# A change to a kernel

A Trainium2 kernel in Tile. Each change is traced through the code before it is run; then its result is given, and at the end why.

## The inputs

From the reference program:

~~~python
kernel_name = 'mk_adj_preln_d4_adj_64_1af81e'
~~~

The reference program's inputs, by name, type and shape:

~~~text
x: float32 [4096, 64]
adj: float32 [4096, 4096]
L0_gnn_r: float32 [1]
L0_gnn_w_att: float32 [128, 1]
L0_gnn_b_att: float32 [1]
L1_gnn_W: float32 [128, 64]
L1_gnn_b: float32 [64]
L2_gnn_W: float32 [2, 128, 64]
L3_gnn_weight: float32 [64, 64]
L3_gnn_bias: float32 [64]
~~~

## The kernel

This version passes the check below. Parts that the changes do not touch are left out, as marked.

~~~python
from contextlib import ExitStack
import concourse.bass as bass
import concourse.tile as tile
from concourse import mybir
from concourse._compat import with_exitstack
F32 = mybir.dt.float32
BF16 = mybir.dt.bfloat16
FP8 = mybir.dt.float8e4
I16 = mybir.dt.int16
I32 = mybir.dt.int32
U32 = mybir.dt.uint32
AF = mybir.ActivationFunctionType
ALU = mybir.AluOpType
AX = mybir.AxisListType
P = 128
N = 4096
D = 64
NCH = N // P
QW = 1024
NQ = N // QW
NB = QW // 512
QCH = QW // P
GC = 2
# ... lines 24 to 33 left out
UNIT = 2.0**7
UNIT_F = 2.0**23
NW = N // 16
NS = 4
LB = 4
NV = 24
NO = 4
# ... lines 41 to 46 stand in the diff
    V, S, G, T = nc.vector, nc.scalar, nc.gpsimd, nc.tensor
    keep = ctx.enter_context(tc.tile_pool(name="keep", bufs=1))
    adjp = ctx.enter_context(tc.tile_pool(name="adjp", bufs=3))
    psum = ctx.enter_context(tc.tile_pool(name="psum", bufs=1, space=bass.MemoryType.PSUM))
    def mm_bank(name):
        return psum.tile([P, 512], F32, tag="mm", bufs=4, name=name)
    def acc_banks(q, name):
        return [psum.tile([P, 512], F32, tag=f"acc{NB * (q % 2) + b}", name=f"{name}{q}_{b}") for b in range(NB)]
    def load_adj(q, g, name):
        t = adjp.tile([P, GC, QW], F32, tag="adj", name=f"{name}_adj{q}_{g}")
# ... lines 57 to 76 left out
    b1_t = keep.tile([P, D], F32, name="b1_t")
    nc.scalar.dma_start(b1_t, b1[None, :].to_broadcast([P, D]))
# ... lines 79 to 83 left out
    V.tensor_scalar(ident, diff, 0.0, None, op0=ALU.is_equal)
# ... lines 85 to 103 left out
    def layernorm_relu(pool, h, name):
# ... lines 105 to 114 left out
        _, inv = root(pool, var, NCH, name)
        V.tensor_mul(cen, cen, over_d(inv))
        V.tensor_scalar_max(h, cen, 0.0)
    def transpose_rows(dst, src, cols, name):
        for m in range(NCH // 4):
            pt = mm_bank(f"{name}_t{m}")
            for k in range(4):
                T.transpose(pt[:cols, k * P : (k + 1) * P], src[:, 4 * m + k, :], ident)
            if m % 2:
                V.tensor_copy(dst[:, m * 512 : (m + 1) * 512], pt[:cols, :])
            else:
                S.copy(dst[:, m * 512 : (m + 1) * 512], pt[:cols, :])
    def adj_product(stat, cols, name, done):
        for q in range(NQ):
            acc = acc_banks(q, name)
            for g in range(NG):
                a = load_adj(q, g, name)
                for c in range(GC):
                    n = g * GC + c
                    for b in range(NB):
                        T.matmul(
                            acc[b][:cols, :], stat[:, n, :cols], a[:, c, b * 512 : (b + 1) * 512],
                            start=(n == 0), stop=(n == NCH - 1),
                        )
            done(q, acc)
    with tc.tile_pool(name="l0", bufs=1) as l0:
# ... lines 141 to 159 left out
        V.tensor_scalar(kap_t, c_t, MIN_NORM, T_SMALL2, op0=ALU.mult, op1=ALU.max)
# ... lines 161 to 163 left out
        with tc.tile_pool(name="l0s", bufs=1) as l0s:
# ... lines 165 to 174 left out
            tn, _ = root(l0s, pn, NCH, "pn")
# ... lines 176 to 183 left out
            S.activation(lb, y1, AF.Ln, scale=-1.0, bias=two_t)
# ... lines 185 to 213 left out
        def work(tag, name, **kw):
            return l0w.tile([P, GC, QW], F32, tag=tag, name=name, **kw)
        def stage1(q, g, st):
            st["w"] = load_adj(q, g, "l0")
            den, gap = work("t1", f"den{q}_{g}"), work("t2", f"gap{q}_{g}")
            pr, y, e = work("t3", f"pr{q}_{g}"), work("t4", f"y{q}_{g}"), work("t5", f"e{q}_{g}")
            st.update(den=den, gap=gap, pr=pr, y=y, e=e)
            for c in range(GC):
                n = g * GC + c
                for b in range(NB):
                    i0 = q * QW + b * 512
                    pd = mm_bank(f"pd{q}_{n}_{b}")
                    T.matmul(pd, lden[:, n * P : (n + 1) * P], rhs[: D + 2, i0 : i0 + 512], start=True, stop=True)
                    pg = mm_bank(f"pg{q}_{n}_{b}")
                    T.matmul(pg, ldis[:, n * P : (n + 1) * P], rhs[: D + 2, i0 : i0 + 512], start=True, stop=True)
                    at = (slice(None), c, slice(b * 512, (b + 1) * 512))
                    V.tensor_scalar_max(den[at], pd, MIN_NORM)
                    V.scalar_tensor_tensor(gap[at], den[at], kap_t, pg, op0=ALU.mult, op1=ALU.max)
                G.tensor_mul(pr[:, c, :], gap[:, c, :], den[:, c, :])
                S.activation(y[:, c, :], pr[:, c, :], AF.Abs_reciprocal_sqrt, bias=floor[:, n : n + 1])
# ... lines 234 to 243 left out
        def stage3(q, g, st, left_bc, acc):
            sig = work("sg", f"sg{q}_{g}", bufs=1)
            for c in range(GC):
                y1, la, lb = (st[k][:, c, :] for k in ("den", "pr", "e"))
                S.activation(la, y1, AF.Ln)
                S.activation(lb, y1, AF.Ln, scale=-1.0, bias=two_t)
            for c in range(GC):
                n = g * GC + c
                S.activation(sig[:, c, :], left_bc, AF.Sigmoid, bias=right[:, n : n + 1])
# ... lines 253 to 266 left out
        def finish(q, acc):
            vt = l0w.tile([D + 1, QW], F32, tag="vt", bufs=1, name=f"vt{q}")
            for b in range(NB):
                S.copy(vt[:, b * 512 : (b + 1) * 512], acc[b][: D + 1, :])
            for m in range(QCH // 4):
                pt = mm_bank(f"vut{q}_{m}").rearrange("p (k d) -> p k d", k=4)
                for k in range(4):
                    col = (4 * m + k) * P
                    T.transpose(pt[:, k, : D + 1], vt[:, col : col + P], ident[: D + 1, : D + 1])
                n = q * QCH + 4 * m
                S.copy(vu[:, n : n + 4, :], pt[:, :, : D + 1])
        steps = [(q, g) for q in range(NQ) for g in range(NG)]
        state, lefts, accs = {}, {}, {}
        with tc.tile_pool(name="l0w", bufs=2) as l0w:
            for k in range(len(steps) + 1):
                if k < len(steps):
                    q, g = steps[k]
                    if g == 0:
                        lefts[q] = l0w.tile([P, QW], F32, tag="left", name=f"left{q}")
                        for b in range(NB):
                            i0 = q * QW + b * 512
                            pb = mm_bank(f"pl{q}_{b}")
                            T.matmul(pb, sel, rhs[:, i0 : i0 + 512], start=True, stop=True)
                            V.tensor_copy(lefts[q][:, b * 512 : (b + 1) * 512], pb)
                    state[k] = {}
                    stage1(q, g, state[k])
                if k > 0:
# ... lines 294 to 296 left out
                    stage3(q, g, state.pop(k - 1), lefts[q], accs[q])
                    if g == NG - 1:
                        finish(q, accs[q])
                if k < len(steps):
                    stage2(*steps[k], state[k])
        with tc.tile_pool(name="l0e", bufs=1) as l0e:
# ... lines 303 to 344 left out
            _, ien = root(l0e, a, NCH, "en")
# ... lines 346 to 350 left out
    lw = ctx.enter_context(tc.tile_pool(name="lw", bufs=2))
# ... lines 352 to 354 left out
    layernorm_relu(ls, ha[:, :, :D], "ln1")
# ... lines 356 to 359 left out
    def l1_done(q, acc):
# ... lines 361 to 363 left out
        for b in range(NB):
            at = slice(b * 512, (b + 1) * 512)
            i0 = q * QW + b * 512
            V.tensor_add(ag[:D, at], acc[b][:D, :], h_t[:, i0 : i0 + 512])
            S.copy(ag[D : D + 1, at], acc[b][D : D + 1, :])
# ... lines 369 to 375 left out
        for m in range(QCH // 4):
            pz = mm_bank(f"pz1_{q}_{m}").rearrange("p (k s e) -> p k s e", k=4, s=2)
# ... lines 378 to 385 left out
        V.tensor_add(z, z, along_d(b1_t, QCH))
# ... lines 387 to 392 left out
        _, inr = root(lw, nr, QCH, f"nr{q}")
# ... lines 394 to 396 left out
    adj_product(ha, D + 1, "l1", l1_done)
    cur = lp.tile([P, NCH, D], F32, tag="h", name="h2")
    layernorm_relu(ls, cur, "ln2")
    for hop in range(2):
# ... lines 401 to 403 left out
        def l2_done(q, acc, hop=hop, cur_t=cur_t, nxt=nxt):
            ag = lw.tile([D + 1, QW], F32, tag="ag", name=f"ag2_{hop}_{q}")
            for b in range(NB):
                V.tensor_copy(ag[:D, b * 512 : (b + 1) * 512], acc[b][:D, :])
            pz = mm_bank(f"pz2_{hop}_{q}").rearrange("p (k e) -> p k e", k=QCH)
# ... lines 409 to 414 left out
            if nxt is not None:
# ... lines 416 to 442 left out
    for q in range(NQ):
        acc = acc_banks(q, "l3")
        cnt = [mm_bank(f"cnt{q}_{b}") for b in range(NB)]
        pend = None
        def product(item):
            n, wt = item
            for b in range(NB):
                T.matmul(
                    acc[b][:D, :], supp[:, n, :], wt[:, b * 512 : (b + 1) * 512],
                    start=(n == NCH - 1), stop=(n == 0),
                )
        for g in reversed(range(NG)):
            a = load_adj(q, g, "l3")
            mask = lw.tile([P, GC, QW], BF16, tag="mask", name=f"mask{q}_{g}")
            V.tensor_scalar(mask, a, 0.0, None, op0=ALU.not_equal)
            for c in reversed(range(GC)):
                n = g * GC + c
                first, last = n == NCH - 1, n == 0
                wt = lw.tile([P, QW], F32, tag="wt", bufs=3, name=f"wt{q}_{n}")
                for b in range(NB):
                    T.matmul(
                        cnt[b], tri, mask[:, c, b * 512 : (b + 1) * 512],
                        start=first, stop=last, skip_group_check=True,
                    )
                if pend is not None:
                    product(pend)
# ... lines 469 to 479 left out
        product(pend)
# ... lines 481 to 490 left out
def neighbours(ctx, tc, x_in, x, sh, adj_t, adj8, a8, over):
    nc = tc.nc
    V, S, G, T = nc.vector, nc.scalar, nc.gpsimd, nc.tensor
    l0 = ctx.enter_context(tc.tile_pool(name="l0", bufs=1))
    l0w = ctx.enter_context(tc.tile_pool(name="l0w", bufs=2))
    l0e = ctx.enter_context(tc.tile_pool(name="l0e", bufs=1))
    strm = ctx.enter_context(tc.tile_pool(name="strm", bufs=3))
    dram = ctx.enter_context(tc.tile_pool(name="dram0", bufs=1, space=bass.MemoryType.DRAM))
    psum = ctx.enter_context(tc.tile_pool(name="psum0", bufs=1, space=bass.MemoryType.PSUM))
    def block(name):
        return l0w.tile([P, 8, D], F32, tag="block", bufs=4, name=name)
    def load(b, v):
        a = strm.tile([P, 4, 512], F32, tag="a", name=f"a0_{b}_{v}")
# ... lines 504 to 510 left out
    io = l0.tile([P, 512], F32, name="io")
    G.iota(io, pattern=[[1, 512]], base=1, channel_multiplier=0, allow_small_or_imprecise_dtypes=True)
    noff = l0.tile([P, LB, 16], F32, name="noff")
    G.iota(
        noff, pattern=[[2 * N, LB], [0, 16]], base=1 - 127 * NCH, channel_multiplier=0,
# ... lines 516 to 525 left out
    V.tensor_scalar(pr_i, pidx, 15, None, op0=ALU.bitwise_and)
    V.tensor_scalar(pc_i, pidx, 4, None, op0=ALU.logical_shift_right)
    V.tensor_scalar_add(pc_f, pc_i, 1.0)
    V.tensor_scalar(cc, io[:, :8], pc_f, None, op0=ALU.is_equal)
    V.tensor_scalar(pr_i, pr_i, 127 + 8, None, op0=ALU.add)
    V.tensor_scalar(pr_i, pr_i, 23, None, op0=ALU.logical_shift_left)
# ... lines 532 to 534 left out
    V.tensor_scalar(pr_i, pidx, 7, 5, op0=ALU.bitwise_and, op1=ALU.logical_shift_left)
    V.tensor_scalar(pc_i, pidx, 3, None, op0=ALU.logical_shift_right)
# ... lines 537 to 539 left out
    V.tensor_scalar_add(io128, io[:, :P], -1.0)
    before = l0.tile([P, P], BF16, name="before")
    V.tensor_scalar(before, sh.diff, 0.0, None, op0=ALU.is_gt)
# ... lines 543 to 553 left out
    V.tensor_scalar(kap_t, c_t, MIN_NORM, T_SMALL2, op0=ALU.mult, op1=ALU.max)
# ... lines 555 to 568 left out
        V.scalar_tensor_tensor(y, e, 5.0, y, op0=ALU.add, op1=ALU.mult)
# ... lines 570 to 573 left out
    def drain(gen):
        try:
            while True:
                next(gen)
        except StopIteration as end:
            return end.value
# ... lines 580 to 592 left out
    def row_stage(beside):
        st, var, right, left = row("st"), row("var"), row("right"), row("left")
        cens = []
        for m in range(NQ):
            beside()
            V.tensor_reduce(st[:, rows_of(m)], x[:, rows_of(m), :], AX.X, ALU.add)
            V.tensor_scalar_mul(st[:, rows_of(m)], st[:, rows_of(m)], 1.0 / D)
            cen, sq = l0w.tile([P, 8, D], F32, tag="cen", bufs=4, name=f"cen{m}"), block(f"sq{m}")
# ... lines 601 to 603 left out
            cens.append(cen)
        V.tensor_scalar(var, var, 1.0 / D, LN_EPS, op0=ALU.mult, op1=ALU.add)
        _, inv = sh.root(l0, var, NCH, "ln0")
        for m in range(NQ):
            beside()
# ... lines 609 to 620 left out
        V.tensor_scalar(tcl, tcl, rc_t, T_MAX, op0=ALU.mult, op1=ALU.min)
        V.tensor_scalar_add(y1, tcl, 1.0)
        S.activation(la, y1, AF.Ln)
        S.activation(lb, y1, AF.Ln, scale=-1.0, bias=two_t)
        V.tensor_scalar(iv, iv, irc_t, 0.5, op0=ALU.mult, op1=ALU.mult)
# ... lines 626 to 630 left out
        for m in range(NQ):
# ... lines 632 to 636 left out
        V.tensor_mul(left, left, la)
        V.tensor_scalar_add(tab[:, :, D + 4], left, sh.batt_t)
        nc.scalar.dma_start(rows_d[1:, :].rearrange("(p n) w -> p n w", p=P), tab)
    def row_rest():
        V.tensor_scalar(beta, x2, negc_t, 1.0, op0=ALU.mult, op1=ALU.add)
        V.tensor_scalar_max(clipb, beta, MIN_NORM)
    keys = {}
# ... lines 644 to 650 stand in the diff
            a = load(b, at)
            if b < EARLY:
                S.copy(a8[b][:, 4 * at : 4 * at + 4, :], a, saturate=False)
            else:
                f8 = strm.tile([P, 4, 512], FP8, tag="f8", name=f"f8_{b}_{at}")
                S.copy(f8, a, saturate=False)
                nc.scalar.dma_start(adj8[b][:, 4 * at : 4 * at + 4, :], f8.bitcast(BF16))
# ... lines 658 to 665 left out
        kt = l0w.tile([P, 512], F32, tag="kt", name=f"kt{u}")
        S.activation(kt, pk, AF.Identity, bias=num[:, part : part + 1])
        for k in range(LB):
            T.transpose(
                keys[b][k // 2][:, k % 2, part * P : part * P + P], kt[:, k * P : (k + 1) * P], sh.ident
            )
        yield
    flags = l0.tile([P, NR, 4], F32, name="flags")
    V.memset(flags, 0.0)
    idx = [l0.tile([P, LB, NS], U32, name=f"idx{b}") for b in range(NR)]
    ovx = [l0.tile([P, NO], U32, name=f"ovx{b}") for b in range(NR)]
    own = [l0.tile([P, NO], U32, name=f"own{b}") for b in range(NR)]
    rows_at = [l0.tile([P, NO], F32, name=f"rows_at{b}") for b in range(NR)]
    turned = [0]
    def lists(nb):
        def tile_(tag, shape, dt=F32):
            return l0e.tile([P] + shape, dt, tag=tag, name=f"{tag}_{nb}")
        k16 = tile_("k16", [LB, 16])
        scr = tile_("scr", [NW])
        for k in range(LB):
            kk = keys[nb][k // 2][:, k % 2, :]
# ... lines 687 to 690 left out
        turned[0] = nb + 1
        V.tensor_reduce(flags[:, nb, 0:1], k16[:, :, 15], AX.X, ALU.max)
        V.tensor_scalar(flags[:, nb, 0:1], flags[:, nb, 0:1], 256.0, None, op0=ALU.is_ge)
        yield 0.3
        ki, wi = tile_("ki", [LB, 16], I32), tile_("wi", [LB, 16], I32)
        wf, vf = tile_("wf", [LB, 16]), tile_("vf", [LB, 16])
        V.tensor_copy(ki, k16)
        V.tensor_scalar(wi, ki, NW - NCH, 4, op0=ALU.bitwise_and, op1=ALU.logical_shift_left)
# ... lines 699 to 702 left out
        V.tensor_scalar(wi, ki, 8, None, op0=ALU.logical_shift_right)
        V.tensor_copy(vf, wi)
        yield 0.8
        cand = tile_("cand", [LB, 3, 16])
# ... lines 707 to 713 left out
        V.tensor_reduce(flags[:, nb, 1:2], vf, AX.XY, ALU.max)
        j8 = tile_("j8", [LB, 8])
        for k in range(LB):
            V.max(j8[:, k, :], cand[:, k].rearrange("p l w -> p (l w)"))
            if k % 2:
                yield 0.4
        ji = tile_("ji", [LB, NS], I32)
        V.tensor_copy(ji, j8[:, :, :NS])
# ... lines 722 to 728 stand in the diff
        V.tensor_mul(rem, rem, cr)
        yield 0.8
        ov, om = tile_("ov", [NV]), tile_("om", [NV])
        rf = rem.rearrange("p k w -> p (k w)")
        for v in range(0, NV, 8):
            V.max(ov[:, v : v + 8], rf)
            if v + 8 < NV:
                V.match_replace(rf, ov[:, v : v + 8], rf, 0.0)
            yield 0.7
        cnt, cnb, at0 = tile_("cnt", [1]), tile_("cnb", [1], BF16), tile_("at0", [1])
        mv = tile_("mv", [2 * NV + 2], BF16)
# ... lines 740 to 746 stand in the diff
        V.tensor_copy(mv[:, 2 * NV + 1 :], p_f)
        V.tensor_copy(flags[:, nb, 2:3], ov[:, NV - 1 : NV])
        yield 1.5
        bi, end = tile_("bi", [1], I32), tile_("end", [1])
        from_, mine = tile_("from", [512], BF16), tile_("mine", [512], BF16)
        V.tensor_copy(at0, pb[:, :1])
        V.tensor_scalar(from_, io, at0, None, op0=ALU.is_gt)
        V.tensor_add(end, at0, cnt)
        V.scalar_tensor_tensor(mine, io, end, from_, op0=ALU.is_le, op1=ALU.mult)
        yield 1.4
        V.tensor_copy(bi, at0)
# ... lines 758 to 764 stand in the diff
        yield 0.7
        got, ei, ti = tile_("got", [NO, 2]), tile_("ei", [NO], I32), tile_("ti", [NO], I32)
        tf, ef, rw = tile_("tf", [NO]), tile_("ef", [NO]), rows_at[nb]
        its, num2 = tile_("its", [NO, NV]), tile_("num2", [NO, 2, NV])
        V.tensor_copy(got, pe[:, :, 2 * NV :])
        V.tensor_scalar(ti, got[:, :, 0], -1.0, p_f, op0=ALU.mult, op1=ALU.add)
        V.tensor_scalar(ti, ti, P - 1, None, op0=ALU.bitwise_and)
        V.tensor_copy(tf, ti)
        yield 0.7
        V.tensor_tensor(its, io128[:, None, :NV].to_broadcast([P, NO, NV]), bc(tf, NV), op=ALU.is_equal)
        V.tensor_mul(
            num2, pe[:, :, : 2 * NV].rearrange("p c (t s) -> p c t s", t=2),
            its[:, :, None, :].to_broadcast([P, NO, 2, NV]),
# ... lines 778 to 780 left out
        yield 1.3
        V.tensor_scalar(ti, ei, 2 * N - 1, None, op0=ALU.bitwise_and)
        V.tensor_scalar_min(ovx[nb], ti, N)
        V.tensor_scalar(ti, ei, 13, None, op0=ALU.logical_shift_right)
        V.tensor_scalar(ef, tf, 0.0, None, op0=ALU.is_gt)
        V.scalar_tensor_tensor(rw, got[:, :, 1], float(NCH), ti, op0=ALU.mult, op1=ALU.add)
        V.scalar_tensor_tensor(rw, rw, float(1 + LB * nb), ef, op0=ALU.add, op1=ALU.mult)
# ... lines 788 to 793 stand in the diff
    NE = LB * NS + NO
    es, hi, s_e, x2e, lfe = {}, {}, {}, {}, {}
    def fetch(dst, at):
        G.indirect_dma_start(
            out=dst, out_offset=None, in_=rows_d, in_offset=bass.IndirectOffsetOnAxis(ap=at, axis=0)
        )
    def gather_slots(nb):
        g, q = divmod(nb, 2)
        if q == 0:
            es[g] = l0w.tile([P, 2, NE, TW], F32, tag="es", name=f"es{g}")
            hi[g] = l0w.tile([P, 2, NO, TW], F32, tag="hi", name=f"hi{g}")
        for k in range(LB):
            for s in range(NS):
                fetch(es[g][:, q, k * NS + s, :], idx[nb][:, k, s : s + 1])
    def gather_packed(nb):
        g, q = divmod(nb, 2)
        for c in range(NO):
            fetch(es[g][:, q, LB * NS + c, :], ovx[nb][:, c : c + 1])
        for c in range(NO):
            fetch(hi[g][:, q, c, :], own[nb][:, c : c + 1])
    def chunk(nb):
        g, q = divmod(nb, 2)
        tiles = slice(LB * nb, LB * nb + LB)
        if q == 0:
            s_e[g] = l0w.tile([P, 2, NE], F32, tag="s_e", name=f"s_e{g}")
            x2e[g] = l0w.tile([P, 2, NE], F32, tag="x2e", name=f"x2e{g}")
            lfe[g] = l0w.tile([P, 2, NE], F32, tag="lfe", name=f"lfe{g}")
        ns = LB * NS
        pd = l0e.tile([P, NE, D], F32, tag="pd", name=f"pd{nb}")
        e, own_ = es[g][:, q], hi[g][:, q]
        V.tensor_mul(
            pd[:, :ns, :].rearrange("p (k s) d -> p k s d", k=LB),
            e[:, :ns, :D].rearrange("p (k s) d -> p k s d", k=LB),
            h[:, tiles, None, :].to_broadcast([P, LB, NS, D]),
        )
        for dst, col in ((x2e, D + 1), (lfe, D + 4)):
            S.copy(
                dst[g][:, q, :ns].rearrange("p (k s) -> p k s", k=LB),
                tab[:, tiles, col : col + 1].to_broadcast([P, LB, NS]),
            )
            S.copy(dst[g][:, q, ns:], own_[:, :, col])
        yield 1.2
        V.tensor_mul(pd[:, ns:, :], e[:, ns:, :D], own_[:, :, :D])
        V.tensor_reduce(s_e[g][:, q, :], pd, AX.X, ALU.add)
        yield 1.9
    def weights(se, e_g, x2i, lf, name):
        nk, ns = se.shape[1:]
        def tile_(tag):
            return l0e.tile([P, nk, ns], F32, tag=f"{tag}{nk}_{ns}", name=f"{tag}{name}")
        xj, right, floor = e_g[:, :, :, D + 1], e_g[:, :, :, D + 2], e_g[:, :, :, D + 3]
        den, gap, pr, y, e, w = (tile_(t) for t in ("den", "gap", "pr", "y", "e", "w"))
        V.tensor_scalar(gap, se, m2c_t, None, op0=ALU.mult)
        V.tensor_mul(den, xj, x2i)
        yield 0.4
        V.scalar_tensor_tensor(den, den, c2_t, gap, op0=ALU.mult, op1=ALU.add)
        V.tensor_add(pr, xj, x2i)
        yield 0.4
        V.tensor_scalar(den, den, 1.0, MIN_NORM, op0=ALU.add, op1=ALU.max)
        V.scalar_tensor_tensor(pr, pr, c_t, gap, op0=ALU.mult, op1=ALU.add)
# ... lines 853 to 855 left out
        V.scalar_tensor_tensor(gap, den, kap_t, pr, op0=ALU.mult, op1=ALU.max)
# ... lines 857 to 867 left out
        V.scalar_tensor_tensor(y, e, 5.0, y, op0=ALU.add, op1=ALU.mult)
        yield 0.2
        V.scalar_tensor_tensor(gap, y, 0.375, gap, op0=ALU.mult, op1=ALU.mult)
# ... lines 871 to 875 left out
        S.activation(pr, den, AF.Ln)
        S.activation(e, den, AF.Ln, scale=-1.0, bias=two_t)
        yield 0.2
        V.scalar_tensor_tensor(den, den, -1.0, gap, op0=ALU.add, op1=ALU.subtract)
        V.tensor_sub(pr, pr, e)
        yield 0.4
        V.scalar_tensor_tensor(pr, den, -2.0, pr, op0=ALU.mult, op1=ALU.add)
# ... lines 883 to 906 stand in the diff
                T.matmul(
                    pv.rearrange("p (k e) -> p k e", k=LB), sh.ident, slots[:, s], start=(s == 0), stop=False,
                    skip_group_check=True,
                )
# ... lines 911 to 921 stand in the diff
        rows = slice(g * 8 + k0, g * 8 + k1)
        pv = vs[g][:, k0:k1, :]
        hh, xi, cb = h[:, rows, :], x2[:, rows], clipb[:, rows]
        def t1(name):
            return l0e.tile([P, nk], F32, tag=f"f_{name}{nk}", name=f"f_{name}{g}_{k0}")
        def fblock(name):
            return block(f"f_{name}{g}_{k0}")[:, :nk, :]
        def sum_d(o, a):
            V.tensor_reduce(o, a, AX.X, ALU.add)
        t, sup = fblock("t"), l0e.tile([P, 8, D], F32, tag="f_sup", name=f"f_sup{g}_{k0}")[:, :nk, :]
        a, fac, u2, den, f, y2, xy, hs = (t1(k) for k in ("a", "fac", "u2", "den", "f", "y2", "xy", "hs"))
        V.tensor_mul(t, hh, pv[:, :, :D])
# ... lines 934 to 937 left out
        V.tensor_mul(sup, pv[:, :, :D], bc(f, D))
        yield 1.4
        V.scalar_tensor_tensor(a, a, m2c_t, pv[:, :, D], op0=ALU.mult, op1=ALU.add)
# ... lines 941 to 954 left out
        iun = yield from inv_root(a, nk, f"un{g}_{k0}")
        V.tensor_mul(a, a, iun)
        V.reciprocal(den, cb)
        V.scalar_tensor_tensor(a, a, rc_t, den, op0=ALU.mult, op1=ALU.mult)
        S.activation(f, a, AF.Tanh)
        yield 0.5
        V.scalar_tensor_tensor(f, f, irc_t, iun, op0=ALU.mult, op1=ALU.mult)
# ... lines 962 to 966 left out
        V.tensor_scalar(a, xy, twoc_t, 1.0, op0=ALU.mult, op1=ALU.add)
# ... lines 968 to 970 left out
        V.scalar_tensor_tensor(den, den, c2_t, a, op0=ALU.mult, op1=ALU.add)
        V.scalar_tensor_tensor(a, y2, c_t, a, op0=ALU.mult, op1=ALU.add)
# ... lines 973 to 996 left out
        ien = yield from inv_root(y2, nk, f"en{g}_{k0}")
# ... lines 998 to 1000 left out
        V.tensor_mul(a, a, ien)
        V.tensor_mul(f, f, ien)
        yield 0.3
        t = fblock("o")
        V.tensor_mul(t, hh, bc(a, D))
        V.tensor_mul(sup, sup, bc(f, D))
        yield 1.4
# ... lines 1008 to 1014 stand in the diff
        packed = [0]
# ... lines 1016 to 1070 stand in the diff
    V, S, G, T = nc.vector, nc.scalar, nc.gpsimd, nc.tensor
    ident, diff, b1_t, b3_t, wab, w3_t, root = sh.ident, sh.diff, sh.b1_t, sh.b3_t, sh.wab, sh.w3_t, sh.root
    def over_d(a, n=NCH):
        return a[:, :, None].to_broadcast([P, n, D])
    def along_d(w, n=NCH):
        return w[:, None, :].to_broadcast([P, n, D])
    def sum_d(out_, a):
        V.tensor_reduce(out_, a, AX.X, ALU.add)
    GR = 8
    res = ctx.enter_context(tc.tile_pool(name="res", bufs=1))
    lw = ctx.enter_context(tc.tile_pool(name="lw", bufs=2))
    psum = ctx.enter_context(tc.tile_pool(name="psum2", bufs=1, space=bass.MemoryType.PSUM))
    for b in range(EARLY, NR):
        a8.append(res.tile([P, NCH, 512], FP8, name=f"a8_{b}"))
# ... lines 1085 to 1088 left out
    y3s = [res.tile([P, NCH, 3 * D + 2], BF16, name=f"y3_{s}") for s in "ab"]
    def bank(tag, name, bufs=2):
        return psum.tile([P, 512], F32, tag=tag, bufs=bufs, name=name)
    def group(m):
        return slice(m * GR, (m + 1) * GR)
    def ln_group(m, name):
        cen = lw.tile([P, GR, D], F32, tag="ln_h", name=f"{name}_h{m}")
        sh.ln_group(lw, x[:, group(m), :], cen, f"{name}_{m}")
        return cen
    def weigh(m, h, y3, w, name, bias=None):
        nw = D if w is None else w.shape[-1]
        pt = bank("t", f"{name}_t{m}").rearrange("p (k i) -> p k i", k=4)
        for k in range(4):
            T.transpose(pt[:, k, :], h[:, 2 * k : 2 * k + 2, :].rearrange("p k d -> p (k d)"), ident)
        ht = lw.tile([P, 4, P], F32, tag="ht", name=f"{name}_h{m}")
        S.copy(ht, pt)
        if nw == D:
            pu = bank("u", f"{name}_u{m}")
            for k in range(4):
                T.matmul(pu[:, k * P : (k + 1) * P], ht[:, k, :], w3_t, start=True, stop=True)
            outs = [(pu.rearrange("p (k e) -> p k e", k=GR), slice(m * GR, m * GR + GR))]
        else:
            pus = [bank("u", f"{name}_u{m}_{s}").rearrange("p (k e) -> p k e", k=4) for s in range(2)]
            for k in range(GR):
                half = slice(k % 2 * D, k % 2 * D + D)
                T.matmul(pus[k % 2][:, k // 2, :], ht[half, k // 2, :], w[half, :], start=True, stop=True)
            outs = [(pus[s], slice(m * GR + s, m * GR + GR, 2)) for s in range(2)]
        for pu, rows in outs:
            n = pu.shape[1]
            yy = pu[:, :, :D]
            S.copy(y3[:, rows, 0:D], yy)
            rest = lw.tile([P, n, D], F32, tag=f"rest{n}", bufs=8 // n, name=f"{name}_r{rows.start}")
            V.tensor_sub(rest, yy, y3[:, rows, 0:D])
            S.copy(y3[:, rows, D : 2 * D], rest)
            V.tensor_sub(y3[:, rows, 2 * D : 3 * D], rest, y3[:, rows, D : 2 * D])
            if nw > D:
                if bias is None:
                    S.copy(base[:, rows, :], pu[:, :, D:])
                else:
                    V.tensor_add(base[:, rows, :], pu[:, :, D:], along_d(bias, n))
    def both(k):
# ... lines 1130 to 1136 stand in the diff
            agg = lw.tile([P, GR, D], F32, tag="agg", bufs=3, name=f"{name}_agg{m}")
            accs = {}
            def part(k, chunks):
                n = m * GR + k
                if k // 2 not in accs:
                    accs[k // 2] = bank("acc", f"{name}_acc{n}", bufs=4).rearrange("p (k e) -> p k e", k=2)
                acc = accs[k // 2][:, k % 2, :cols]
                for c in chunks:
                    T.matmul(
                        acc, a8[n // 4][:, c, n % 4 * P : (n % 4 + 1) * P], y3[:, c, :cols],
                        start=(c == first[0] and k % 2 == 0), stop=(c == last[-1] and not itself),
                        skip_group_check=True,
                    )
            def end(k):
                if itself:
                    n = m * GR + k
                    T.matmul(
                        accs[k // 2][:, k % 2, :cols], idb, y3[:, n, :cols], start=False, stop=True,
                        skip_group_check=True,
                    )
# ... lines 1157 to 1164 stand in the diff
                    end(k)
                continue
            for k in range(GR):
                part(k, first)
                part(k, last)
                end(k)
                if k == 5:
                    beside(order[at - 1])
    with tc.manual_schedule(
        engines={mybir.EngineType.PE, mybir.EngineType.DVE, mybir.EngineType.Activation, mybir.EngineType.Pool}
    ):
        tri_f = res.tile([P, P], F32, name="tri_f")
        tri = res.tile([P, P], BF16, name="tri")
        fill_f = res.tile([P, P], F32, name="fill_f")
        fill = res.tile([P, P], BF16, name="fill")
        low_t = res.tile([P, 1], F32, name="low_t")
        V.memset(low_t, -(128.0 - MAX_NEIGH) * UNIT)
        V.tensor_scalar(tri_f, diff, 0.0, -UNIT, op0=ALU.is_lt, op1=ALU.mult)
        V.scalar_tensor_tensor(tri, ident, 128.0 * UNIT, tri_f, op0=ALU.mult, op1=ALU.add)
        V.tensor_scalar(fill_f, diff, 0.0, -UNIT, op0=ALU.is_gt, op1=ALU.mult)
# ... lines 1185 to 1193 stand in the diff
            dg = dgs[m]
            joined(acc, agg[:, 2 * k2 : 2 * k2 + 2, :])
            V.tensor_scalar_max(dg[:, 2 * k2 : 2 * k2 + 2], acc[:, :, 3 * D], 1.0)
            if k2 < GR // 2 - 1:
                return
            rows = group(m)
            V.reciprocal(dg, dg)
            z = agg
            V.tensor_mul(z, z, over_d(dg, GR))
            V.tensor_add(z, z, base[:, rows, :])
            V.tensor_scalar_max(z, z, 0.0)
            sq = lw.tile([P, GR, D], F32, tag="sq", name=f"zsq{m}")
            S.activation(sq, z, AF.Square)
            nr = lw.tile([P, GR], F32, tag="nr", name=f"nr{m}")
            sum_d(nr, sq)
            V.tensor_scalar_max(nr, nr, L2_EPS * L2_EPS)
            _, inr = root(lw, nr, GR, f"nr{m}")
            V.tensor_mul(z, z, over_d(inr, GR))
            V.tensor_add(x[:, rows, :], x[:, rows, :], z)
# ... lines 1213 to 1221 stand in the diff
            pair = agg[:, 2 * k2 : 2 * k2 + 2, :]
            joined(acc, pair)
            V.tensor_add(pair, pair, base[:, m * GR + 2 * k2 : m * GR + 2 * k2 + 2, :])
            if k2 == GR // 2 - 1:
                S.activation(agg, agg, AF.Tanh)
                aggs[m] = agg
                return True
        def second_y(m):
            weigh(m, aggs[m], y3s[0], both(2), "l2b")
        product(
            y3s[1], 3 * D, "l2a", up, lambda: weigh(NQ - 1, hs[NQ - 1], y3s[1], both(1), "l2"), up, hop, second_y
        )
        def l2b_done(m, k2, acc, agg):
            if hop(m, k2, acc, agg):
                V.tensor_add(x[:, group(m), :], x[:, group(m), :], agg)
                hs[m] = ln_group(m, "ln3")
                V.tensor_add(x[:, group(m), :], x[:, group(m), :], along_d(b3_t, GR))
        def third_y(m):
            weigh(m, hs[m], y3s[1], None, "l3")
        product(y3s[0], 3 * D, "l2b", up, lambda: second_y(NQ - 1), down, l2b_done, third_y)
        y3 = y3s[1]
        def weighted(q, accs, item):
            c, wts = item
            for k in range(8):
                T.matmul(
                    accs[k // 2][:, k % 2, : 3 * D], wts[k // 4][:, (k % 4) * P : (k % 4 + 1) * P].bitcast(BF16),
                    y3[:, c, : 3 * D], start=(c == NCH - 1 and k % 2 == 0), stop=(c == 0), skip_group_check=True,
                )
        for q in range(NQ):
            accs = [bank("acc", f"l3_acc{q}_{k}", bufs=4).rearrange("p (k e) -> p k e", k=2) for k in range(4)]
            cnt = [bank("t" if b else "u", f"cnt{q}_{b}") for b in range(2)]
            pend = None
            for c in reversed(range(NCH)):
# ... lines 1255 to 1258 left out
                wts = [lw.tile([P, 512], I16, tag=f"wt{b}", bufs=3, name=f"wt{q}_{c}_{b}") for b in range(2)]
                if pend is not None:
# ... lines 1261 to 1265 left out
                S.activation(wts[1], cnt[1], AF.Relu, bias=low_t)
# ... lines 1267 to 1270 left out
            rows = slice(q * GR, (q + 1) * GR)
            agg = lw.tile([P, GR, D], F32, tag="agg", bufs=3, name=f"l3_agg{q}")
            for k2 in range(4):
                joined(accs[k2], agg[:, 2 * k2 : 2 * k2 + 2, :])
            z = lw.tile([P, GR, D], F32, tag="sq", name=f"z3_{q}")
            V.scalar_tensor_tensor(z, agg, 2.0**27, x[:, rows, :], op0=ALU.mult, op1=ALU.add)
            nc.sync.dma_start(out[:, rows, :], z)
class Shared:
    def __init__(self, ctx, tc, x_in, r_in, w_att, b_att, w1, b1, w2, w3, b3):
        nc = tc.nc
        self.nc = nc
        keep = ctx.enter_context(tc.tile_pool(name="keep", bufs=1))
        self.x = keep.tile([P, NCH, D], F32, name="x")
        self.r_t = keep.tile([P, 1], F32, name="r_t")
        nc.scalar.dma_start(self.r_t, r_in[None, :].to_broadcast([P, 1]))
        self.batt_t = keep.tile([P, 1], F32, name="batt_t")
        nc.scalar.dma_start(self.batt_t, b_att[None, :].to_broadcast([P, 1]))
        self.wl_t = keep.tile([P, D], F32, name="wl_t")
        nc.scalar.dma_start(self.wl_t, w_att[:D, :].rearrange("d o -> o d").to_broadcast([P, D]))
        self.wr_t = keep.tile([P, D], F32, name="wr_t")
        nc.scalar.dma_start(self.wr_t, w_att[D:, :].rearrange("d o -> o d").to_broadcast([P, D]))
        self.wab = keep.tile([P, 3, 2, D], F32, name="wab")
        self.w3_t = keep.tile([P, P], F32, name="w3_t")
        nc.vector.memset(self.w3_t, 0.0)
        for half in (slice(0, D), slice(D, P)):
            for s in range(2):
                nc.scalar.dma_start(self.wab[half, 0, s, :], w1[(1 - s) * D : (2 - s) * D, :])
            nc.scalar.dma_start(self.wab[half, 1:3, :, :], w2.rearrange("k (s d) e -> d k s e", s=2))
            nc.scalar.dma_start(self.w3_t[half, half], w3)
        self.b1_t = keep.tile([P, D], F32, name="b1_t")
        nc.scalar.dma_start(self.b1_t, b1[None, :].to_broadcast([P, D]))
        self.b3_t = keep.tile([P, D], F32, name="b3_t")
        nc.scalar.dma_start(self.b3_t, b3[None, :].to_broadcast([P, D]))
        self.diff = keep.tile([P, P], F32, name="diff")
        nc.gpsimd.iota(
            self.diff, pattern=[[1, P]], base=0, channel_multiplier=-1, allow_small_or_imprecise_dtypes=True
        )
        self.ident = keep.tile([P, P], F32, name="ident")
        nc.vector.tensor_scalar(self.ident, self.diff, 0.0, None, op0=ALU.is_equal)
    def root(self, pool, a, n, name):
        V, S = self.nc.vector, self.nc.scalar
# ... lines 1312 to 1321 left out
    def ln_group(self, pool, xx, h, name, block=None):
        V, S = self.nc.vector, self.nc.scalar
        st = pool.tile([P, 8], F32, tag="ln_st", name=f"{name}_st")
        if block is None:
            def block(k):
                return pool.tile([P, 8, D], F32, tag="ln_b", name=k)
        cen, sq = block(f"{name}_c"), block(f"{name}_sq")
        V.tensor_reduce(st, xx, AX.X, ALU.add)
        V.tensor_scalar_mul(st, st, 1.0 / D)
        V.tensor_sub(cen, xx, st[:, :, None].to_broadcast([P, 8, D]))
        S.activation(sq, cen, AF.Square)
        var = pool.tile([P, 8], F32, tag="ln_v", name=f"{name}_v")
        V.tensor_reduce(var, sq, AX.X, ALU.add)
        V.tensor_scalar(var, var, 1.0 / D, LN_EPS, op0=ALU.mult, op1=ALU.add)
        _, inv = self.root(pool, var, 8, name)
        V.tensor_mul(cen, cen, inv[:, :, None].to_broadcast([P, 8, D]))
        V.tensor_scalar_max(h, cen, 0.0)
@with_exitstack
def tile_gnn_stack(ctx: ExitStack, tc: tile.TileContext, x_in, adj_t, r_in, w_att, b_att, w1, b1, w2, w3, b3, out):
# ... lines 1341 to 1344 left out
    with ExitStack() as quick:
        dram = quick.enter_context(tc.tile_pool(name="dram", bufs=1, space=bass.MemoryType.DRAM))
        adj8 = {b: dram.tile([P, NCH, 256], BF16, name=f"adj8_{b}") for b in range(EARLY, NR)}
# ... lines 1348 to 1350 left out
        with ExitStack() as first:
            neighbours(first, tc, x_in, sh.x, sh, adj_t, adj8, a8, over)
        with tc.tile_pool(name="psumf", bufs=1, space=bass.MemoryType.PSUM) as pf:
# ... lines 1354 to 1364 left out
def kernel(x, adj, L0_gnn_r, L0_gnn_w_att, L0_gnn_b_att, L1_gnn_W, L1_gnn_b, L2_gnn_W, L3_gnn_weight, L3_gnn_bias):
# ... lines 1366 to 1382 left out
    for name, a in given.items():
        a = np.ascontiguousarray(a)
        arrays[f"in_{name}"] = a
        args.append(nc.dram_tensor(f"in_{name}", a.shape, mybir.dt.from_np(a.dtype), kind="ExternalInput").ap())
    args.append(nc.dram_tensor("out_0", (P, NCH, D), F32, kind="ExternalOutput").ap())
# ... lines 1388 to 1391 left out
~~~

## The check

Each version is built for the chip and then run in the instruction-level simulator with its race detector on. The run must end, and the outputs must be finite and agree with the reference within bounds. A version can fail by a data race, a semaphore race, a deadlock, NaN or inf, wrong values, a read of memory that it has not written, or a refusal by the build. The simulator fills memory that was never written with NaN and refuses most reads of bytes that still belong to an earlier tile. Tile gives a tile its slot at its first write; tiles of one tag take their slots in the order in which the code first writes them, while other ready work may be reordered; a deadlock over slots is found when the kernel is built. The race detector takes semaphore waits and drains, with what follows from them, as order. Queue order serves between TensorE's matmuls and transposes, except in the row-tile case below; on another engine it does not order a compute instruction's write after an earlier compute instruction's read, whatever the distance. It also counts as data races, when nothing orders them, two engines on one PSUM bank and 32-partition quadrant, reads included; two matmuls from different row tiles of one tiling mode into one bank and quadrant; and two Pool instructions in which different Q7 cores both read or both write the same 16 partitions, the cores being counted from each operand's start partition. A wait on an engine's compute instruction covers its earlier compute instructions. Most reads of SBUF or PSUM bytes last written under another tensor's name are refused, padding included.

## Change 1, to the kernel above

~~~diff
--- before.py
+++ after.py
@@ -41,6 +41,9 @@
 DQ = D + 1
 TW = D + 5
 NR = N // 512
+HOLD, FETCH = -1.0, 1000.0
+STREAM_AT, PACE_MB, PACKED = 7.0, 3.55, 5.0
+ROWS_AT, PACE_DMA, LANDED, SUMMED, BACKLOG, SLOW = 46.0, 1.27, 5.0, 6.0, 20.0, 1.1
 EARLY = 3
 def general(ctx, tc, x_in, adj_t, r_in, w_att, b_att, w1, b1, w2, w3, b3, out):
     nc = tc.nc
@@ -644,7 +647,7 @@
     def pack(u):
         b, part = divmod(u, 2)
         if part == 0:
-            keys[b] = [psum.tile([P, 2, NW], F32, tag="k", bufs=2, name=f"keys{b}_{s}") for s in range(2)]
+            keys[b] = [psum.tile([P, 2, NW], F32, tag="k", bufs=4, name=f"keys{b}_{s}") for s in range(2)]
         pk = psum.tile([P, 512], F32, tag="pk", bufs=2, name=f"pk{u}")
         for v in range(4):
             at = part * 4 + v
@@ -722,7 +725,9 @@
         V.tensor_scalar(ji, ji, 2 * N - 1, None, op0=ALU.bitwise_and)
         V.tensor_scalar_min(idx[nb], ji, N)
         yield 0.6
+        yield HOLD
         gather_slots(nb)
+        yield FETCH + PACE_DMA * LB * NS
         rem = tile_("rem", [LB, 48])
         cr = cand.rearrange("p k l w -> p k (l w)")
         V.tensor_tensor(rem, cr, j8[:, :, NS - 1 : NS].to_broadcast([P, LB, 48]), op=ALU.is_lt)
@@ -740,7 +745,7 @@
         V.tensor_scalar(om, ov, 0.0, None, op0=ALU.is_gt)
         V.tensor_reduce(cnt, om, AX.X, ALU.add)
         V.tensor_copy(cnb, cnt)
-        pb = psum.tile([P, 512], F32, tag="s", bufs=2, name=f"pb{nb}")
+        pb = psum.tile([P, 512], F32, tag="s", bufs=1, name=f"pb{nb}")
         T.matmul(pb[:, :1], before, cnb, start=True, stop=True)
         V.tensor_copy(mv[:, :NV], ov)
         V.tensor_sub(mv[:, NV : 2 * NV], ov, mv[:, :NV])
@@ -758,7 +763,7 @@
         V.tensor_scalar(bi, bi, P - 1, None, op0=ALU.bitwise_and)
         V.tensor_copy(mv[:, 2 * NV : 2 * NV + 1], bi)
         V.tensor_scalar(flags[:, nb, 3:4], end, float(NO * P), 0.0, op0=ALU.subtract, op1=ALU.max)
-        pc = psum.tile([P, 512], F32, tag="s", bufs=2, name=f"pc{nb}")
+        pc = psum.tile([P, 512], F32, tag="s", bufs=1, name=f"pc{nb}")
         pe = pc[:, : NO * (2 * NV + 2)].rearrange("p (c e) -> p c e", c=NO)
         for c in range(NO):
             T.matmul(pe[:, c, :], mine[:, c * P : (c + 1) * P], mv, start=True, stop=True, skip_group_check=True)
@@ -788,6 +793,7 @@
         V.tensor_scalar_min(own[nb], rw, float(N))
         yield 1.3
         gather_packed(nb)
+        yield FETCH + PACE_DMA * 2 * NO
         V.scalar_tensor_tensor(rw, ti, float(P), got[:, :, 1], op0=ALU.mult, op1=ALU.add)
         V.scalar_tensor_tensor(rw, rw, 1.0, ef, op0=ALU.add, op1=ALU.mult)
         yield 0.4
@@ -883,24 +889,25 @@
         V.tensor_mul(w, w, pr)
         yield 0.4
         return w
-    vs, summed = {}, set()
+    vs, spot = {}, {}
+    def spots(nb):
+        spot[nb] = l0w.tile([P, NO, 512], F32, tag="spot", name=f"spot{nb}")
+        for c in range(NO):
+            V.tensor_scalar(spot[nb][:, c, :], io, rows_at[nb][:, c : c + 1], None, op0=ALU.is_equal)
+            yield 0.48
     def sums(g, q0, q1):
         part = slice(q0, q1)
         w = yield from weights(
             s_e[g][:, part, :], es[g][:, part, :, :], x2e[g][:, part, :], lfe[g][:, part, :], f"{g}_{q0}"
         )
         if q0 == 0:
-            vs[g] = l0w.tile([P, 8, DQ], F32, tag="vs", name=f"vs{g}")
+            vs[g] = l0w.tile([P, 8, DQ], F32, tag="vs", bufs=4, name=f"vs{g}")
         for q in range(q0, q1):
             nb = 2 * g + q
-            spot = l0w.tile([P, NO, 512], F32, tag="spot", name=f"spot{nb}")
-            for c in range(NO):
-                V.tensor_scalar(spot[:, c, :], io, rows_at[nb][:, c : c + 1], None, op0=ALU.is_equal)
-                yield 0.4
             ek = es[g][:, q, :, :DQ]
             V.tensor_mul(ek, ek, bc(w[:, q - q0, :], DQ))
             yield 1.5
-            bank = psum.tile([P, 512], F32, tag="v", bufs=2, name=f"v{nb}")
+            bank = psum.tile([P, 512], F32, tag="v", bufs=1, name=f"v{nb}")
             pv = bank[:, : LB * DQ]
             slots = es[g][:, q, : LB * NS, :DQ].rearrange("p (k s) e -> p s k e", k=LB)
             for s in range(NS):
@@ -911,11 +918,10 @@
             for c in range(NO):
                 for k in range(LB):
                     T.matmul(
-                        pv[:, k * DQ : (k + 1) * DQ], spot[:, c, k * P : (k + 1) * P],
+                        pv[:, k * DQ : (k + 1) * DQ], spot[nb][:, c, k * P : (k + 1) * P],
                         es[g][:, q, LB * NS + c, :DQ], start=False, stop=(c == NO - 1 and k == LB - 1),
                         skip_group_check=True,
                     )
-            summed.add(nb)
             S.copy(vs[g][:, q * LB : q * LB + LB, :], pv.rearrange("p (k e) -> p k e", k=LB))
     def finish(g, k0, k1):
         nk = k1 - k0
@@ -1008,7 +1014,6 @@
         V.tensor_add(sup, sup, t)
         V.tensor_add(x[:, rows, :], x[:, rows, :], sup)
         yield 1.4
-    PACE_MB, PACE_DMA, LANDED, SLOW = 3.6, 1.27, 8.0, 1.1
     engines = {mybir.EngineType.PE, mybir.EngineType.DVE, mybir.EngineType.Activation, mybir.EngineType.Pool}
     with tc.manual_schedule(engines=engines):
         units = [pack(u) for u in range(2 * NR)]
@@ -1016,55 +1021,82 @@
         def pack_one():
             next(units[packed[0] // 4])
             packed[0] += 1
+        def arrives(m):
+            return STREAM_AT + PACE_MB * (m + 1)
         def can_pack():
             b, v = divmod(packed[0], 8)
-            return b < NR and (v < 3 or turned[0] >= b)
+            return b < NR and (v < 3 or turned[0] >= b - 1)
         row_stage(pack_one)
-        now, pool_at = 44.0, 52.0
-        arrived = [38.0 + PACE_MB * (m - 8) for m in range(8 * NR)]
-        listed, begun, chunks = 0, [], 0
-        landed, side = [], []
-        todo = [lists(nb) for nb in range(NR)]
-        ends = []
-        row_rest_done = False
-        follow = {
-            1: [sums(0, 0, 2), finish(0, 0, 8)],
-            3: [sums(1, 0, 2), finish(1, 0, 8)],
-            5: [sums(2, 0, 2), finish(2, 0, 8)],
-            6: [sums(3, 0, 1)],
-            7: [sums(3, 1, 2), finish(3, 0, 8)],
-        }
-        pending = []
-        while listed < NR or pending or side:
-            while can_pack() and arrived[packed[0]] <= now + 1.0:
+        row_rest()
+        clock = {"now": ROWS_AT, "pool": ROWS_AT + 6.0}
+        landed, freed, done = {}, {}, set()
+        def list_ready(nb):
+            return arrives(8 * nb + 7) + PACKED if packed[0] >= 8 * nb + 8 else None
+        def list_hold(nb):
+            g = nb // 2
+            return freed.get(g - 2) if g > 1 else 0.0
+        def list_done(nb):
+            landed[nb] = clock["pool"] + LANDED
+        def sums_done(nb):
+            if nb % 2:
+                freed[nb // 2] = clock["now"] + SUMMED
+        def after(*names):
+            return lambda nb: clock["now"] if all(n in done for n in names) else None
+        class Job:
+            def __init__(self, kind, nb, gen, ready, end=None):
+                self.kind, self.nb, self.gen, self.ready, self.end = kind, nb, gen, ready, end
+                self.held = False
+        def freed_by(nb):
+            return [("sum", nb // 2 * 2 - 1)] if nb > 1 else []
+        queues = {k: [] for k in ("list", "chunk", "sum", "spot", "finish")}
+        for nb in range(NR):
+            g, q = divmod(nb, 2)
+            queues["list"].append(Job("list", nb, lists(nb), list_ready, list_done))
+            queues["chunk"].append(Job("chunk", nb, chunk(nb), landed.get))
+            queues["spot"].append(Job("spot", nb, spots(nb), after(("list", nb), *freed_by(nb))))
+            if g == NQ - 1:
+                queues["sum"].append(
+                    Job("sum", nb, sums(g, q, q + 1), after(("chunk", nb), ("spot", nb)), sums_done)
+                )
+            elif q:
+                need = [(k, n) for k in ("chunk", "spot") for n in (nb - 1, nb)]
+                queues["sum"].append(Job("sum", nb, sums(g, 0, 2), after(*need), sums_done))
+            if q:
+                queues["finish"].append(Job("finish", nb, finish(g, 0, 8), after(("sum", nb))))
+        while any(queues.values()):
+            now = clock["now"]
+            while can_pack() and arrives(packed[0]) <= now + 1.0:
                 pack_one()
-            job = None
-            if listed < NR and packed[0] >= 8 * (listed + 1):
-                job = todo[listed]
-            elif pending and pending[0][1] <= now and (pending[0][0] < 4 or pending[0][0] // 2 * 2 - 3 in summed):
-                job = pending[0][2]
-            elif side:
-                job = side[0]
-            if job is None:
-                times = [max(t, now) for _, t, _ in pending[:1]]
+            hungry = clock["pool"] - now < BACKLOG
+            order = ["list", "chunk", "sum", "spot", "finish"] if hungry else ["chunk", "sum", "list", "spot", "finish"]
+            heads = [queues[k][0] for k in order if queues[k]]
+            times = []
+            for job in heads:
+                at = list_hold(job.nb) if job.held else job.ready(job.nb)
+                if at is not None:
+                    times.append((max(at, now), job))
+            runs = [job for at, job in times if at <= now]
+            if not runs:
+                waits = [at for at, _ in times]
                 if can_pack():
-                    times.append(arrived[packed[0]])
-                now = max(now + 0.1, min(times))
+                    waits.append(arrives(packed[0]))
+                clock["now"] = max(now + 0.1, min(waits))
                 continue
+            job = runs[0]
+            job.held = False
             try:
-                now += SLOW * next(job)
+                step = next(job.gen)
+                if step == HOLD:
+                    job.held = True
+                elif step >= FETCH:
+                    clock["pool"] = max(clock["pool"], now) + step - FETCH
+                else:
+                    clock["now"] = now + SLOW * step
             except StopIteration:
-                if side and job is side[0]:
-                    side.pop(0)
-                elif pending and job is pending[0][2]:
-                    nb = pending.pop(0)[0]
-                    side.extend(follow.get(nb, []))
-                else:
-                    if listed == 0:
-                        row_rest()
-                    pool_at = max(pool_at, now) + PACE_DMA * (LB * NS + 2 * NO)
-                    pending.append((listed, pool_at + LANDED, chunk(listed)))
-                    listed += 1
+                queues[job.kind].pop(0)
+                done.add((job.kind, job.nb))
+                if job.end is not None:
+                    job.end(job.nb)
         V.tensor_reduce(over, flags.rearrange("p b f -> p (b f)"), AX.X, ALU.add)
 def layers123(ctx, tc, x, sh, adj8, a8, out):
     nc = tc.nc
@@ -1130,7 +1162,7 @@
         return wab[:, k, :, :].rearrange("d s e -> d (s e)")
     def joined(acc, agg):
         V.tensor_reduce(agg, acc[:, :, : 3 * D].rearrange("p k (s d) -> p k d s", s=3), AX.X, ALU.add)
-    def product(y3, cols, name, made, tail, order, done, beside, itself=False):
+    def product(y3, cols, name, made, tail, order, done, beside, itself=False, behind={}):
         first = [c for m in made[:-1] for c in range(m * GR, m * GR + GR)]
         last = range(made[-1] * GR, made[-1] * GR + GR)
         for at, m in enumerate(order):
@@ -1157,8 +1189,11 @@
                 if k % 2 == 1:
                     done(m, k // 2, accs[k // 2], agg)
             if at == 0:
-                for k in range(GR):
-                    part(k, first)
+                for g in made[:-1]:
+                    for k in range(GR):
+                        part(k, range(g * GR, g * GR + GR))
+                    if g in behind:
+                        behind[g]()
                 tail()
                 for k in range(GR):
                     part(k, last)
@@ -1185,9 +1220,11 @@
         V.scalar_tensor_tensor(fill, ident, -129.0 * UNIT, fill_f, op0=ALU.mult, op1=ALU.add)
         hs = {}
         V.memset(y3s[0][:, :, 3 * D : 3 * D + 1], 1.0)
-        for m in range(NQ - 1):
+        dgs = {}
+        def first_y(m):
             weigh(m, ln_group(m, "ln1"), y3s[0], both(0), "l1", bias=b1_t)
-        dgs = {}
+        first_y(0)
+        first_y(1)
         def l1_done(m, k2, acc, agg):
             if k2 == 0:
                 dgs[m] = lw.tile([P, GR], F32, tag="dg", name=f"dg{m}")
@@ -1213,9 +1250,9 @@
             hs[m] = ln_group(m, "ln2")
         up, down = list(range(NQ)), list(reversed(range(NQ)))
         product(
-            y3s[0], 3 * D + 1, "l1", up,
-            lambda: weigh(NQ - 1, ln_group(NQ - 1, "ln1"), y3s[0], both(0), "l1", bias=b1_t),
+            y3s[0], 3 * D + 1, "l1", up, lambda: None,
             up, l1_done, lambda m: weigh(m, hs[m], y3s[1], both(1), "l2"), itself=True,
+            behind={0: lambda: first_y(2), 1: lambda: first_y(3)},
         )
         aggs = {}
         def hop(m, k2, acc, agg):
~~~

### Trace

**Step 1. The diff in order.**
- New constants HOLD, FETCH and pacing numbers.
- `keys` tag "k" goes from bufs 2 to 4.
- `lists` gains `yield HOLD` before `gather_slots` and FETCH yields after both gathers. Tag "s" goes from bufs 2 to 1.
- `spot` moves from `sums` into a new generator `spots`; `summed` goes. "vs" goes from bufs 2 to 4, and "v" from 2 to 1.
- `can_pack` uses `turned[0] >= b - 1`. `row_rest()` runs right after `row_stage`. The dispatcher becomes five queues of `Job`.
- `product` loops by group and calls `behind`. Groups 2 and 3 of the first y are made there, and `dgs` moves up.

**Step 2. PSUM count in `neighbours`.** A `[P, 2, NW]` F32 tile is 2·256·4 = 2048 B, one bank. Before: k 2 + pk 2 + s 2 + v 2 = 8. After: 4 + 2 + 1 + 1 = 8. The Trainium skill's PSUM page gives 8 banks, so it fits exactly.

**Step 3. Can packing write a keys slot whose reader is issued later?** Each b takes two tiles, so b reuses the slots of b-2. The first writes are the transposes of v = 3, and steps v = 0..2 load, copy to FP8 and build pk, without writing `keys`.
- b = 1: turned ≥ 0 holds, and its slots are fresh.
- b = 2: needs turned ≥ 1. `turned[0] = nb + 1` is set after list 0 has issued its reads of `keys[0]`.
- b = 7: needs turned ≥ 6, so list 5 has read `keys[5]`.

The slot's readers stand earlier in program order, so the PE wait is satisfiable. List nb asks for `packed[0] >= 8 * nb + 8`, which needs only list nb-2 past its turn, and that list is complete. No cycle.

**Step 4. Tag "s" with one slot.** In one list, `pb` is written by a matmul and read by `V.tensor_copy(at0, pb[:, :1])`, before the matmuls into `pe`. `pe` is read by `got` and `num2` before that list ends. The list queue runs only its head, so `pb` of nb+1 comes after. A HOLD falls before `pb`, with no "s" tile open.

**Step 5. Tag "v" with one slot.** Sums run one job at a time. Inside `sums(g, 0, 2)`, q = 0 ends with `S.copy(vs...)` before q = 1 issues its first matmul. The first matmul of each bank (s = 0, start) covers all 260 columns, and the rest accumulate.

**Step 6. Are `es`, `hi`, `s_e`, `x2e`, `lfe` (bufs 2) overwritten or waited on from ahead?** `es[2]` is first written by `gather_slots(4)`, behind HOLD. `list_hold(4)` returns `freed.get(0)`, which is None until `sums_done(1)`. At that point sum 1, the last reader of `es[0]`, is fully issued. For nb = 6 it is `freed[1]`, set by sum 3. For nb = 5 and 7 the same value holds. `hi[g]` is written later in the same list, and its readers are in `chunk`, before the sum. `s_e[g]` is first written in chunk 2g, which needs `landed`, hence list 2g complete, hence the same hold. Closed.

**Step 7. `spot`.** Two slots; spot nb reuses that of nb-2. `freed_by(2)` and `freed_by(3)` give ("sum", 1); 4 and 5 give ("sum", 3); 6 and 7 give ("sum", 5). All these names exist, since groups 0..2 have only odd sum jobs and group 3 has 6 and 7. Spots 0 and 1 are both held for sum 1 in two slots. `rows_at[nb]` is rewritten after `gather_packed`; could `spots` read the earlier value? Its ready test asks for ("list", nb) in `done`, which closes that. Sum 6 reads `spot[6]` and sum 7 `spot[7]`, each after its spot job.

**Step 8. Can the dispatcher find `min(waits)` of nothing?** First trip: packing runs and list 0 becomes ready. With list 4 held, lists 0..3 are done, so chunks 0..3 have finite times and spots 0 and 1 are free. Sum 1 then runs and sets `freed[0]`. With list 6 held, spots 2 and 3 follow sum 1, and sum 3 sets `freed[1]`. At the end, spot 7 follows sum 5, sum 7 follows, and finish 7 last. A finite head is always present. `HOLD` equals -1.0 and resets at the next run; a FETCH step of 1020.32 goes to the pool clock, 20.32 net. Printed yields are below 1000.

**Step 9. New interleavings.** `finish` may now alternate with sums. Its tags are `f_*` and "block"; weights use names such as `den2_20`; chunk uses "pd"; lists use their own. The only shared results are `vs[g]`, with four slots for four groups, and `x` rows, which Tile orders. The tags inside `inv_root` are left out; only finish is seen to call it, and the finishes run in turn.

**Step 10. `row_rest` early.** It reads `x2` and `negc_t`, and writes `beta` and `clipb`. The seen `row_stage` precedes it; the lines that fill `x2` are left out. The only printed reader of `clipb` is finish, later.

**Step 11. SBUF.** The growth is "vs": two more tiles of 8·65·4 = 2080 B, 4160 B in all. The rest of l0 and l0e is partly left out, so no exact total exists. The large visible parts (es 22080, spot 16384, three a8 49152, strm 30720, block and cen 16384) leave the pools well filled but show no overflow.

**Step 12. `product`.** For l1, `made[:-1]` is [0, 1, 2]. Group 0's chunks 0..7 run for k = 0..7, then `first_y(2)` writes rows 16..23. Chunks 8..15 run, then `first_y(3)` writes rows 24..31. Then come chunks 16..23, and after the empty tail chunks 24..31. Every y3 row is written before it is read, and column 3D is memset earlier. Does start still hit only once per bank? c = 0 with k even comes first; k odd at c = 0 then finds its columns' bits clear and overwrites, as the PSUM page states. Later groups carry no start. Banks: acc 4, t 2, u 2, total 8; the four accumulators stay open while `weigh` takes only t and u. `base` rows and the `x` reads of `first_y(3)` precede any `l1_done`. Other products get `behind={}` and keep the same chunk set.

**Step 13. Weighing.** No printed line yields a certain fault. The riskiest new access is `gather_slots(4)` into the slot of `es[0]`, closed by `return freed.get(g - 2) if g > 1 else 0.0` with `sums_done`. Next is the keys slot, closed by `turned[0] >= b - 1`. The residual risk is space from the 4160 B, then an unseen shared tag. The forecast is a pass.

Verdict before the run: it passes the check (chance of passing: 77 in 100).

### Result

The version passed the check. It also gave the right result on a Trainium2 chip.

## Why change 1 passed

A near version deadlocked:

~~~text
DeadlockException: Deadlock detected!
Tile spot2_1235 (needed by I-1236, InstTensorScalarPtr from kernel.py::896) is waiting for a slot of tag 'spot' of pool 'l0w' (bufs=2); all of that tag's slots are held by spot0_926, spot1_1218.
Tile a0_4_5_1344 (needed by I-1345, InstDMACopy from kernel.py::507) is waiting for a slot of tag 'a' of pool 'strm' (bufs=3); all of that tag's slots are held by a0_4_2_1275, a0_4_3_1290, a0_4_4_1322.
If the tiles on a line above must be live at the same time, raise bufs= for their tag or give some of them another tag.
  line 1423, in kernel: with tile.TileContext(nc) as tc:
~~~

From that version to this one:

~~~diff
--- before.py
+++ after.py
@@ -902,5 +902,5 @@
         )
         if q0 == 0:
-            vs[g] = l0w.tile([P, 8, DQ], F32, tag="vs", name=f"vs{g}")
+            vs[g] = l0w.tile([P, 8, DQ], F32, tag="vs", bufs=4, name=f"vs{g}")
         for q in range(q0, q1):
             nb = 2 * g + q
@@ -1047,4 +1047,6 @@
                 self.kind, self.nb, self.gen, self.ready, self.end = kind, nb, gen, ready, end
                 self.held = False
+        def freed_by(nb):
+            return [("sum", nb // 2 * 2 - 1)] if nb > 1 else []
         queues = {k: [] for k in ("list", "chunk", "sum", "spot", "finish")}
         for nb in range(NR):
@@ -1052,5 +1054,5 @@
             queues["list"].append(Job("list", nb, lists(nb), list_ready, list_done))
             queues["chunk"].append(Job("chunk", nb, chunk(nb), landed.get))
-            queues["spot"].append(Job("spot", nb, spots(nb), after(("list", nb))))
+            queues["spot"].append(Job("spot", nb, spots(nb), after(("list", nb), *freed_by(nb))))
             if g == NQ - 1:
                 queues["sum"].append(
~~~

The easiest place to break was tag `spot`. It has two slots in pool `l0w`, but the one-hot tiles are now written by separate `spots` jobs, before the `sums` job whose matmuls read them. Spots 0 and 1 fill both slots and are read only in `sums(0, 0, 2)`, issued as job ("sum", 1).

The near version queued spots with `after(("list", nb))`. Spot 2 could therefore be issued once list 2 was done, ahead of sum 1. Its message shows this: `spot2_1235` waits for a slot while `spot0_926` and `spot1_1218` hold both. Likely mechanism: the manual schedule keeps VectorE in written order, and the multiply by `w` that the slot-freeing matmuls need stands behind spot 2's `tensor_scalar`. The second line, `a0_4_5_1344`, is likely a consequence of the same stall.

Here `*freed_by(nb)` adds `("sum", nb // 2 * 2 - 1)`. Spots 2 and 3 wait for sum 1, 4 and 5 for sum 3, 6 and 7 for sum 5. Each slot's readers are then written before its next writer. The same diff also raises `vs` from two slots to four; the message does not name that tag, and the two changes were not run apart.

The rule comes from the message and the code: under a fixed order, the release of a slot must not depend on work that stands, on the same engine, behind the write that waits for it. The near version got no program, so nothing of it reached a chip. This version was right on the chip as well.

The trace in hindsight. The forecast was right. Step 7 decided it: it recounted `freed_by` for 2 to 7 as sums 1, 1, 3, 3, 5, 5, checked that those job names exist, and saw both slots held for sum 1. The near version's message confirms that risk. Step 13, however, named `gather_slots(4)` and the keys slot as the riskiest and left `spot` out.

Steps 9 (`inv_root`), 10 (`x2`) and 11 (the SBUF total) rested on left-out lines. The passing build settles the doubt about space, and the passing run leaves no fault seen from early `row_rest()` or an unseen shared tag.

To carry over. When a tile's writes move out of the job that reads it into a separately dispatched job under a manual schedule, count the slots of its tag and check that the dispatcher cannot issue the next writer before the last reader of the slot it reuses.
